# A change to a kernel

A Trainium2 kernel in raw Bass. Each change is traced through the code before it is run; then its result is given, and at the end why.

## The inputs

The reference program's inputs, by name, type and shape:

~~~text
dense_ctx: float32 [2048, 16]
ids: int32 [2048, 39]
tbl_0: float32 [125000, 64]
tbl_1: float32 [1000, 64]
tbl_2: float32 [1250, 64]
tbl_3: float32 [1000, 64]
tbl_4: float32 [125000, 64]
tbl_5: float32 [125000, 64]
tbl_6: float32 [1250, 64]
tbl_7: float32 [12500, 64]
tbl_8: float32 [12500, 64]
tbl_9: float32 [12500, 64]
tbl_10: float32 [1000, 64]
tbl_11: float32 [1250, 64]
tbl_12: float32 [1000, 64]
tbl_13: float32 [12500, 64]
tbl_14: float32 [12500, 64]
tbl_15: float32 [1250, 64]
tbl_16: float32 [1000, 64]
tbl_17: float32 [12500, 64]
tbl_18: float32 [1250, 64]
tbl_19: float32 [1000, 64]
tbl_20: float32 [1000, 64]
tbl_21: float32 [1000, 64]
tbl_22: float32 [1250, 64]
tbl_23: float32 [1000, 64]
tbl_24: float32 [1000, 64]
tbl_25: float32 [12500, 64]
tbl_26: float32 [1250, 64]
tbl_27: float32 [1000, 64]
tbl_28: float32 [1000, 64]
tbl_29: float32 [1000, 64]
tbl_30: float32 [1000, 64]
tbl_31: float32 [1000, 64]
tbl_32: float32 [1000, 64]
tbl_33: float32 [1000, 64]
tbl_34: float32 [1250, 64]
tbl_35: float32 [12500, 64]
tbl_36: float32 [1000, 64]
tbl_37: float32 [1000, 64]
tbl_38: float32 [1000, 64]
W_top1: float32 [757, 512]
b_top1: float32 [512]
W_top2: float32 [512, 256]
b_top2: float32 [256]
W_top3: float32 [256, 1]
~~~

## The kernel

This version passes the check below. Parts that the changes do not touch are left out, as marked.

~~~python
from contextlib import ExitStack
import concourse.bass as bass
from concourse import mybir
ALU = mybir.AluOpType
ACT = mybir.ActivationFunctionType
AX = mybir.AxisListType
F32 = mybir.dt.float32
BF16 = mybir.dt.bfloat16
F32R = mybir.dt.float32r
I32 = mybir.dt.int32
P = 128
BATCH = 2048
CHUNK = 512
CHUNKS = BATCH // CHUNK
TILES = CHUNK // P
DIM = 64
FIELDS = 39
DENSE = 16
VOCAB = [125000, 1000, 1250, 1000, 125000, 125000, 1250, 12500, 12500, 12500, 1000, 1250, 1000, 12500, 12500,
         1250, 1000, 12500, 1250, 1000, 1000, 1000, 1250, 1000, 1000, 12500, 1250, 1000, 1000, 1000, 1000,
         1000, 1000, 1000, 1250, 12500, 1000, 1000, 1000]
SHELVES = 125
W8, W10, WMID = 8, 10, 100
F8 = [f for f in range(FIELDS) if VOCAB[f] == SHELVES * W8]
F10 = [f for f in range(FIELDS) if VOCAB[f] == SHELVES * W10]
EARLY = F8 + F10
MIDDLE = [f for f in range(FIELDS) if VOCAB[f] == SHELVES * WMID]
LARGE = [f for f in range(FIELDS) if VOCAB[f] > SHELVES * WMID]
NE, NA, NB = len(EARLY), len(MIDDLE), len(LARGE)
NL = NA + NB
ORDER = EARLY + MIDDLE + LARGE
SUMMED = (1, 4, 5, 5)
NMID = max(SUMMED)
ROW_SUMMED = (1, 3)
PAIR_SUMMED = tuple(m for m in range(NMID) if m not in ROW_SUMMED)
LANE = 32
PER_GROUP = P // LANE
GROUPS = NE // PER_GROUP
GROUP_W = [W8 if ORDER[g * PER_GROUP] in F8 else W10 for g in range(GROUPS)]
G8 = GROUP_W.count(W8)
BATCHES = [(0, 3), (3, G8), (G8, GROUPS)]
PARTS = 3
PAIR_ROWS = 16
PIECES = 4
STAGES = 4
STAGE_COLS = PAIR_ROWS * WMID
SLOT_COLS = WMID // PIECES
SLOT_HALVES = [(0, 13), (13, SLOT_COLS)]
LANE_PLAN = [[0, 1, 6], [2, 3, 6], [4, 5]]
ONE_ROW = 3 * LANE + PARTS * NA
RE = 3 * LANE
NQ = 2 * NB
NBCOL = NQ + DENSE + 1
RB = PARTS * NBCOL
KCH = 6
KROWS = [126, 126, 126, 126, 126, P]
SELECTS = ["FE", 0, 1, 2, "FL", 3, 4, "F5", 5]
SEL_ROWS = {"FE": 126, 0: 126, 1: 126, 2: 126, "FL": 126, 3: 126, 4: 126, "F5": P, 5: P}
SEL_DEPTH = {"FE": RE, 0: RE, 1: RE, 2: RE, "FL": P, 3: P, 4: RE, "F5": P, 5: RB}
H1, H2 = 512, 256
M1, M2 = H1 // P, H2 // P
ROUND = 12582912.0
C_PART, C_J8, C_J10, C_INV, C_OFF, C_NEGW, C_B2 = range(7)
O_W3 = C_B2 + M2
O_BAND = O_W3 + M2 * LANE
BAND = 2 * PAIR_ROWS + LANE - 2
NFC = O_BAND + BAND
O_ID = 0
O_LANES = O_ID + P
O_SUM = O_LANES + GROUPS * P
O_SEL = O_SUM + 8 * LANE
O_SLOT = O_SEL + len(SELECTS) * P
NBC = O_SLOT + WMID
HOTS = 8
ROW_RING = 2 * TILES
ZS, ZRING = 3, 4
SPREAD_FIELDS = {0: NE, 1: 4 * PER_GROUP}
SPREAD = [(c, f) for c in (0, 1) for f in list(range(SPREAD_FIELDS[c])) + list(range(NE, NE + SUMMED[c]))]
SLOT_SPREAD = 2
SLOTS_BY_DVE = (4, 5, 6)
def mid_row(c, i):
    return c * LANE + NE + i if i < 4 else NE + SUMMED[0] + sum(max(n - 4, 0) for n in SUMMED[:c]) + i - 4
def build_tower(nc, ids_rows, ids_cols, dense_rows, early_tabs, mid_tabs, gathered, w1, w2, fconst, bconst, out):
    with ExitStack() as ctx:
        def sb(name, shape, dt):
            return ctx.enter_context(nc.sbuf_tensor(name, shape, dt))
        def ps(name):
            return ctx.enter_context(nc.psum_tensor(name, [P, CHUNK], F32))
        def sem(name):
            return ctx.enter_context(nc.semaphore(name))
        shelf_dram = nc.dram_tensor("shelf_scratch", (CHUNKS, LANE, CHUNK), BF16, kind="Internal").ap()
        slot_dram = nc.dram_tensor("slot_scratch", (PER_GROUP, CHUNKS, LANE // PER_GROUP, CHUNK), BF16, kind="Internal").ap()
        fc = sb("fc", [P, NFC], F32)
        bc = sb("bc", [P, NBC], BF16)
        shelf_h = sb("shelf_h", [P, CHUNK], BF16)
        slot_h = sb("slot_h", [P, CHUNK], BF16)
        idc = sb("idc", [P, CHUNKS * TILES, NL], I32)
        mid_shelf = sb("mid_shelf", [P, CHUNKS * TILES, NMID], F32)
        mid_slot = sb("mid_slot", [P, CHUNKS * TILES, NMID], F32)
        stage = sb("stage", [P, STAGES, STAGE_COLS], F32)
        tparts = sb("tparts", [P, NE, LANE], BF16)
        trest = sb("trest", [P, 3 * PER_GROUP * W8], F32)
        mid_rest = sb("mid_rest", [P, WMID], F32)
        mid_sums = sb("mid_sums", [P, max(len(ROW_SUMMED), 1), WMID], F32)
        mparts = sb("mparts", [P, NMID, PARTS, WMID], BF16)
        mid_picked = sb("mid_picked", [P, 2, NMID, WMID], F32)
        hots = sb("hots", [P, HOTS, PER_GROUP, CHUNK], BF16)
        mid_hots = sb("mid_hots", [P, NMID, CHUNK], BF16)
        slot_b = sb("slot_b", [P, GROUPS, CHUNK], BF16)
        picked = sb("picked", [P, GROUPS, CHUNK], BF16)
        rows = sb("rows", [P, ROW_RING, NL, DIM], F32)
        asum = sb("asum", [P, TILES, NA], F32)
        arest = sb("arest", [P, TILES, NA], F32)
        aparts = sb("aparts", [P, TILES, P], BF16)
        bsum = sb("bsum", [P, TILES, NQ], F32)
        brest = sb("brest", [P, TILES, NQ], F32)
        bparts = sb("bparts", [P, CHUNKS * TILES, PARTS, NBCOL], BF16)
        dense = sb("dense", [P, CHUNKS * TILES, DENSE + 1], F32)
        s = sb("s", [P, 2, CHUNK], BF16)
        s_b = sb("s_b", [P, CHUNK], BF16)
        factors = sb("factors", [P, 3, CHUNK], F32)
        z = sb("z", [P, ZS, CHUNK], F32)
        z_hi = sb("z_hi", [P, ZRING, CHUNK], F32R)
        z_lo = sb("z_lo", [P, ZRING, CHUNK], F32R)
        w1_hi = sb("w1_hi", [P, KCH, H1], F32R)
        w1_lo = sb("w1_lo", [P, KCH, H1], F32R)
        w2_hi = sb("w2_hi", [P, M1, H2], F32R)
        w2_lo = sb("w2_lo", [P, M1, H2], F32R)
        h1_hi = sb("h1_hi", [P, M1, CHUNK], F32R)
        h1_lo = sb("h1_lo", [P, M1, CHUNK], F32R)
        h2 = sb("h2", [P, M2, CHUNK], F32)
        y_sb = sb("y_sb", [P, CHUNKS, P], F32)
        w1_early = rows[:, TILES:, :, :].rearrange("p t k d -> p (t k d)")[:, 0:(KCH - 1) * H1]
        w1_raw = [w1_early[:, k * H1:(k + 1) * H1] for k in range(KCH - 1)] + [y_sb[:, :, :].rearrange("p c n -> p (c n)")]
        w2_raw = h2[:, :, :].rearrange("p a (k n) -> p (a k) n", n=H2)
        idr = z[:, 0, :].bitcast(I32)
        shelf_f = z[:, 1, :]
        ident = bc[:, O_ID:O_ID + P]
        slots = bc[:, O_SLOT:NBC]
        ph = [ps(f"ph{m}") for m in range(M1)]
        G0, G1, S0, S1 = ps("g0"), ps("g1"), ps("s0"), ps("s1")
        SEL_BANKS = [S0, S1]
        ids_in = sem("ids_in")
        fc_in = sem("fc_in")
        bc1_in = sem("bc1_in")
        bc2_in = sem("bc2_in")
        bc3_in = sem("bc3_in")
        idc_in = sem("idc_in")
        dense_in = sem("dense_in")
        w1_in = sem("w1_in")
        w1_last_in = sem("w1_last_in")
        w2_in = sem("w2_in")
        stage_in = [sem(f"stage_in{i}") for i in range(STAGES)]
        hots_in = [sem(f"hots_in{i}") for i in range(HOTS)]
        mid_hots_in = sem("mid_hots_in")
        slots_in = [sem(f"slots_in{n}") for n in range(PER_GROUP)]
        shelf_out = sem("shelf_out")
        slot_out = sem("slot_out")
        rows_a_in = [sem(f"rows_a_in{t}") for t in range(ROW_RING)]
        rows_b_in = [sem(f"rows_b_in{t}") for t in range(ROW_RING)]
        y_out = sem("y_out")
        cleared = sem("cleared")
        ids_calc = sem("ids_calc")
        shelf_ready = sem("shelf_ready")
        slot_ready = sem("slot_ready")
        mid_ids_calc = sem("mid_ids_calc")
        dense_calc = sem("dense_calc")
        table_calc = sem("table_calc")
        mid_calc = sem("mid_calc")
        a_calc = sem("a_calc")
        b_calc = sem("b_calc")
        w1_rounded = sem("w1_rounded")
        w1_split = sem("w1_split")
        w2_rounded = sem("w2_rounded")
        w2_split = sem("w2_split")
        shelf_spread = sem("shelf_spread")
        shelf_copied = sem("shelf_copied")
        slot_spread = sem("slot_spread")
        slot_copied = sem("slot_copied")
        slot_copied_dve = sem("slot_copied_dve")
        table_summed = sem("table_summed")
        mid_summed = sem("mid_summed")
        rows_summed = sem("rows_summed")
        hot_ready = sem("hot_ready")
        mid_hot_ready = sem("mid_hot_ready")
        looked_up = sem("looked_up")
        picked_ready = sem("picked_ready")
        lanes_summed = sem("lanes_summed")
        early_ready = sem("early_ready")
        mid_looked_up = sem("mid_looked_up")
        mid_picked_ready = sem("mid_picked_ready")
        a_summed = sem("a_summed")
        b_summed = sem("b_summed")
        a_turned = sem("a_turned")
        b_turned = sem("b_turned")
        late_a_ready = sem("late_a_ready")
        late_b_ready = sem("late_b_ready")
        selected = sem("selected")
        factor_ready = sem("factor_ready")
        z_ready = sem("z_ready")
        z_high_ready = sem("z_high_ready")
        z_low_ready = sem("z_low_ready")
        l1_done = sem("l1_done")
        h1_done = sem("h1_done")
        h1_high_ready = sem("h1_high_ready")
        h1_low_ready = sem("h1_low_ready")
        l2_done = sem("l2_done")
        h2_ready = sem("h2_ready")
        y_done = sem("y_done")
        y_ready = sem("y_ready")
        def spread_count(c, f):
            return SPREAD.index((c, f)) + 1
        def slot_count(c, g):
            return c * GROUPS + g + 1 - sum(c > 0 or x < g for x in SLOTS_BY_DVE)
        def spread_group(c, g):
            return c < 2 and g * PER_GROUP < SPREAD_FIELDS[c]
        def hot_loads(c, g):
            u = c * GROUPS + g
            return sum(not spread_group(v // GROUPS, v % GROUPS) for v in range(u % HOTS, u + 1, HOTS))
        def mid_picks(c, t, a):
            return sum(SUMMED[:c]) * TILES + t * SUMMED[c] + a
        def mid_loads(c):
            return 16 * sum(1 + (SUMMED[x] > 4) for x in range(2, c + 1))
        def rows_a(c):
            return 16 * sum(NA - SUMMED[x] for x in range(c % 2, c + 1, 2))
        def rows_b(c):
            return 16 * NB * (c // 2 + 1)
        def selects(c, which):
            return c * len(SELECTS) + SELECTS.index(which) + 1
        block = ctx.enter_context(nc.Block())
        @block.sync
        def _(sp):
            def load_ids():
                sp.dma_start(idr, ids_rows).then_inc(ids_in, 16)
            def load_dense():
                sp.dma_start(dense[:, :, :], dense_rows).then_inc(dense_in, 16)
            def load_select():
                sp.dma_start(bc[:, O_SUM:], bconst[:, O_SUM:]).then_inc(bc3_in, 16)
            def load_lanes():
                sp.dma_start(bc[:, O_LANES:O_SUM], bconst[:, O_LANES:O_SUM]).then_inc(bc2_in, 16)
            def load_table(b, q):
                n, w = b * PIECES + q, early_tabs[b].shape[1] // (STAGES * PAIR_ROWS - 1)
                if n >= STAGES:
                    sp.wait_ge(table_summed, n - STAGES + 1)
                a, e = q * PAIR_ROWS * w, min((q + 1) * PAIR_ROWS * w, early_tabs[b].shape[1])
                sp.dma_start(stage[:, q, 0:e - a], early_tabs[b][:, a:e]).then_inc(stage_in[q], 16)
            def load_middle(m, q):
                if m == 0:
                    sp.wait_ge(table_summed, (len(BATCHES) - 1) * PIECES + q + 1)
                elif m - 1 in ROW_SUMMED:
                    sp.wait_ge(rows_summed, 2 * (ROW_SUMMED.index(m - 1) * PIECES + q + 1))
                else:
                    sp.wait_ge(mid_summed, PAIR_SUMMED.index(m - 1) * PIECES + q + 1)
                a, e = q * STAGE_COLS, min((q + 1) * STAGE_COLS, mid_tabs[m].shape[1])
                sp.dma_start(stage[:, q, 0:e - a], mid_tabs[m][:, a:e]).then_inc(stage_in[q], 16)
            def load_weights():
                sp.dma_start(w1_early, w1[:, 0:(KCH - 1) * H1]).then_inc(w1_in, 16)
                sp.dma_start(w1_raw[KCH - 1], w1[:, (KCH - 1) * H1:]).then_inc(w1_last_in, 16)
            def load_weights2():
                sp.dma_start(w2_raw, w2).then_inc(w2_in, 16)
            def store_ids():
                sp.wait_ge(slot_ready, 1)
                sp.dma_start(shelf_dram.rearrange("c f n -> (c f) n"), shelf_h[:, :]).then_inc(shelf_out, 16)
                for lane in range(PER_GROUP):
                    sp.dma_start(slot_dram[lane].rearrange("c g n -> (c g) n"), slot_h[lane:P:PER_GROUP, :]
                                 ).then_inc(slot_out, 16)
            def load_shelves(c, g):
                u = c * GROUPS + g
                sp.wait_ge(looked_up, u - HOTS + 1)
                sp.wait_ge(shelf_out, 16)
                sp.dma_start(hots[:, u % HOTS, :, :],
                             shelf_dram[c:c + 1, g * PER_GROUP:(g + 1) * PER_GROUP, :]
                             .rearrange("c f n -> c (f n)").partition_broadcast(P)).then_inc(hots_in[u % HOTS], 16)
            def load_mid_shelves(c):
                if SUMMED[c - 1]:
                    sp.wait_ge(mid_looked_up, (4, 8, 12, 16)[c - 1])
                sp.wait_ge(shelf_out, 16)
                n = min(SUMMED[c], 4)
                sp.dma_start(mid_hots[:, 0:n, :],
                             shelf_dram[c:c + 1, NE:NE + n, :]
                             .rearrange("c f n -> c (f n)").partition_broadcast(P)).then_inc(mid_hots_in, 16)
                if SUMMED[c] > 4:
                    a = mid_row(c, 4)
                    sp.dma_start(mid_hots[:, 4:SUMMED[c], :],
                                 shelf_dram[0:1, a:a + SUMMED[c] - 4, :]
                                 .rearrange("c f n -> c (f n)").partition_broadcast(P)).then_inc(mid_hots_in, 16)
            def load_slots(c):
                sp.wait_ge(picked_ready, c * GROUPS)
                sp.wait_ge(slot_out, 16 * PER_GROUP)
                for lane in range(PER_GROUP):
                    sp.dma_start(slot_b[lane * LANE:(lane + 1) * LANE, :, :],
                                 slot_dram[lane, c:c + 1, 0:GROUPS, :].partition_broadcast(LANE)).then_inc(slots_in[lane], 16)
            def store_y(c):
                sp.wait_ge(y_ready, c + 1)
                sp.dma_start(out[c * TILES:(c + 1) * TILES, :], y_sb[0:P:LANE, c, :]).then_inc(y_out, 16)
            load_ids()
            load_table(0, 0)
            load_table(0, 1)
            load_table(0, 2)
            load_table(0, 3)
            load_lanes()
            load_table(1, 0)
            load_table(1, 1)
            load_table(1, 2)
            load_table(1, 3)
            load_table(2, 0)
            load_table(2, 1)
            load_table(2, 2)
            load_table(2, 3)
            load_select()
            load_weights()
            load_weights2()
            store_ids()
            load_dense()
            load_middle(0, 0)
            load_middle(0, 1)
            load_middle(0, 2)
            load_middle(0, 3)
            load_middle(1, 0)
            load_middle(1, 1)
            load_middle(1, 2)
            load_middle(1, 3)
            load_middle(2, 0)
            load_middle(2, 1)
            load_middle(2, 2)
            load_middle(2, 3)
            load_shelves(1, 4)
            load_shelves(1, 5)
            load_shelves(1, 6)
            load_middle(3, 0)
            load_middle(3, 1)
            load_middle(3, 2)
            load_middle(3, 3)
            load_middle(4, 0)
            load_middle(4, 1)
            load_middle(4, 2)
            load_middle(4, 3)
            load_shelves(2, 0)
            load_shelves(2, 1)
            load_shelves(2, 2)
            load_shelves(2, 3)
            load_shelves(2, 4)
            load_shelves(2, 5)
            load_shelves(2, 6)
            load_slots(2)
            load_mid_shelves(2)
            load_shelves(3, 0)
            load_shelves(3, 1)
            load_shelves(3, 2)
            load_shelves(3, 3)
            load_mid_shelves(3)
            load_slots(3)
            load_shelves(3, 4)
            load_shelves(3, 5)
            load_shelves(3, 6)
            store_y(0)
            store_y(1)
            store_y(2)
            store_y(3)
            sp.wait_ge(y_out, 16 * CHUNKS)
        @block.gpsimd
        def _(pool):
            def fetch_a(c, t):
                n = c * TILES + t
                if c == 1 and t == 0:
                    pool.wait_ge(w1_split, KCH - 1)
                if c >= 2:
                    pool.wait_ge(a_summed, n - ROW_RING + 1)
                for i in range(SUMMED[c], NA):
                    pool.indirect_dma_start(rows[:, n % ROW_RING, i, :], None, gathered[i],
                                            bass.IndirectOffsetOnAxis(ap=idc[:, n, i:i + 1], axis=0)
                                            ).then_inc(rows_a_in[n % ROW_RING], 16)
            def fetch_b(c, t):
                n = c * TILES + t
                if c >= 2:
                    pool.wait_ge(b_summed, n - ROW_RING + 1)
                for i in range(NA, NL):
                    pool.indirect_dma_start(rows[:, n % ROW_RING, i, :], None, gathered[i],
                                            bass.IndirectOffsetOnAxis(ap=idc[:, n, i:i + 1], axis=0)
                                            ).then_inc(rows_b_in[n % ROW_RING], 16)
            pool.memset(tparts[:, :, :], 0.0)
            pool.memset(aparts[:, :, 0:ONE_ROW], 0.0)
            pool.memset(aparts[:, :, ONE_ROW:], 1.0)
            pool.memset(bparts[:, :, :, :], 0.0).then_inc(cleared, 1)
            pool.wait_ge(idc_in, 16)
            for c in range(CHUNKS):
                for t in range(TILES):
                    fetch_a(c, t)
                for t in range(TILES):
                    fetch_b(c, t)
        @block.vector
        def _(dve):
            def ids():
                dve.wait_ge(ids_in, 16)
                dve.wait_ge(fc_in, 16)
                dve.tensor_scalar(shelf_f, idr, fc[:, C_INV:C_INV + 1], fc[:, C_OFF:C_OFF + 1], ALU.mult,
                                  ALU.add).then_inc(ids_calc, 1)
                dve.wait_ge(ids_calc, 1)
                dve.tensor_scalar(shelf_h[:, :], shelf_f, ROUND, ROUND, ALU.add, ALU.subtract).then_inc(shelf_ready, 1)
                dve.wait_ge(shelf_ready, 1)
                dve.scalar_tensor_tensor(out=slot_h[:, :], in0=shelf_h[:, :], scalar=fc[:, C_NEGW:C_NEGW + 1],
                                         in1=idr, op0=ALU.mult, op1=ALU.add).then_inc(slot_ready, 1)
            def mid_ids():
                dve.wait_ge(idc_in, 16)
                dve.tensor_scalar(mid_shelf[:, :, :], idc[:, :, 0:NMID], 1.0 / WMID, 0.5 / WMID - 0.5, ALU.mult,
                                  ALU.add).then_inc(mid_ids_calc, 1)
                dve.wait_ge(mid_ids_calc, 1)
                dve.tensor_scalar(mid_shelf[:, :, :], mid_shelf[:, :, :], ROUND, ROUND, ALU.add,
                                  ALU.subtract).then_inc(mid_ids_calc, 1)
                dve.wait_ge(mid_ids_calc, 2)
                dve.scalar_tensor_tensor(out=mid_slot[:, :, :], in0=mid_shelf[:, :, :], scalar=-float(WMID),
                                         in1=idc[:, :, 0:NMID], op0=ALU.mult, op1=ALU.add).then_inc(mid_ids_calc, 1)
            def split(value, rest, part, calc, base):
                dve.tensor_copy(part(0), value).then_inc(calc, 1)
                dve.wait_ge(calc, base + 1)
                dve.tensor_tensor(rest, value, part(0), ALU.subtract).then_inc(calc, 1)
                dve.wait_ge(calc, base + 2)
                dve.tensor_copy(part(1), rest).then_inc(calc, 1)
                dve.wait_ge(calc, base + 3)
                dve.tensor_tensor(part(2), rest, part(1), ALU.subtract).then_inc(calc, 1)
            def split_dense():
                dve.wait_ge(dense_in, 16)
                dve.wait_ge(cleared, 1)
                split(dense[:, :, :], dense[:, :, :], lambda i: bparts[:, :, i, NQ:], dense_calc, 0)
            def split_tables(b):
                g, e = BATCHES[b]
                fa, fb, w = g * PER_GROUP, e * PER_GROUP, GROUP_W[g]
                n = (fb - fa) * w
                dve.wait_ge(cleared, 1)
                dve.wait_ge(table_summed, (b + 1) * PIECES)
                split(ph[b][0:SHELVES, 0:n].rearrange("p (f w) -> p f w", w=w),
                      trest[0:SHELVES, 0:n].rearrange("p (f w) -> p f w", w=w),
                      lambda i: tparts[0:SHELVES, fa:fb, i * w:(i + 1) * w], table_calc, 4 * b)
            def row_sum(m, q, x):
                n = ROW_SUMMED.index(m)
                a, e = SLOT_HALVES[x]
                dve.wait_ge(stage_in[q], 16 * (len(BATCHES) + m + 1))
                dve.tensor_reduce(mid_sums[0:SHELVES, n, q * SLOT_COLS + a:q * SLOT_COLS + e],
                                  stage[0:SHELVES, q, a * DIM:e * DIM].rearrange("p (w d) -> p w d", d=DIM), AX.X,
                                  ALU.add).then_inc(rows_summed, 1)
            def split_rows(m):
                n = ROW_SUMMED.index(m)
                dve.wait_ge(rows_summed, 2 * (n + 1) * PIECES)
                split(mid_sums[0:SHELVES, n, :], mid_rest[0:SHELVES, :],
                      lambda i: mparts[0:SHELVES, m, i, :], mid_calc, 4 * m)
            def split_mid(m, bank):
                dve.wait_ge(mid_summed, (PAIR_SUMMED.index(m) + 1) * PIECES)
                split(bank[0:SHELVES, 0:WMID], mid_rest[0:SHELVES, :],
                      lambda i: mparts[0:SHELVES, m, i, :], mid_calc, 4 * m)
            def split_w1(k):
                dve.wait_ge(w1_rounded, k + 1)
                dve.tensor_tensor(w1_lo[:, k, :], w1_raw[k], w1_hi[:, k, :].bitcast(F32),
                                  ALU.subtract).then_inc(w1_split, 1)
            def split_w2():
                dve.wait_ge(w2_rounded, 1)
                dve.tensor_tensor(w2_lo[:, :, :], w2_raw, w2_hi[:, :, :].bitcast(F32),
                                  ALU.subtract).then_inc(w2_split, 1)
            def hot(c, g):
                u = c * GROUPS + g
                if spread_group(c, g):
                    dve.wait_ge(shelf_copied, spread_count(c, (g + 1) * PER_GROUP - 1))
                else:
                    dve.wait_ge(hots_in[u % HOTS], 16 * hot_loads(c, g))
                dve.tensor_scalar(hots[0:SHELVES, u % HOTS, :, :], hots[0:SHELVES, u % HOTS, :, :],
                                  fc[0:SHELVES, C_PART:C_PART + 1], None, ALU.is_equal).then_inc(hot_ready, 1)
            def mid_hot(c):
                if c < 2:
                    dve.wait_ge(shelf_copied, spread_count(c, NE + SUMMED[c] - 1))
                else:
                    dve.wait_ge(mid_hots_in, mid_loads(c))
                dve.tensor_scalar(mid_hots[0:SHELVES, 0:SUMMED[c], :], mid_hots[0:SHELVES, 0:SUMMED[c], :],
                                  fc[0:SHELVES, C_PART:C_PART + 1], None, ALU.is_equal).then_inc(mid_hot_ready, 1)
            def slot_copy(c, g, bank):
                dve.wait_ge(slot_spread, c * GROUPS + g + 1)
                dve.tensor_copy(slot_b[:, g, :], bank[:, :]).then_inc(slot_copied_dve, 1)
            def pick(c, g, bank):
                if c == 0 and g in SLOTS_BY_DVE:
                    dve.wait_ge(slot_copied_dve, SLOTS_BY_DVE.index(g) + 1)
                elif c < SLOT_SPREAD:
                    dve.wait_ge(slot_copied, slot_count(c, g))
                elif g == 0:
                    for lane in range(PER_GROUP):
                        dve.wait_ge(slots_in[lane], 16 * (c - SLOT_SPREAD + 1))
                if c and g == 0:
                    dve.wait_ge(lanes_summed, c)
                dve.wait_ge(looked_up, c * GROUPS + g + 1)
                j = C_J8 if GROUP_W[g] == W8 else C_J10
                dve.scalar_tensor_tensor(out=picked[:, g, :], in0=slot_b[:, g, :], scalar=fc[:, j:j + 1],
                                         in1=bank[:, :], op0=ALU.is_equal, op1=ALU.mult).then_inc(picked_ready, 1)
            def mid_pick(c, t, a, b, bank, n):
                dve.wait_ge(mid_ids_calc, 3)
                dve.wait_ge(bc3_in, 16)
                if c and t == 0 and a == 0:
                    dve.wait_ge(a_calc, 4 * c)
                dve.wait_ge(mid_looked_up, n)
                for i in range(a, b):
                    dve.scalar_tensor_tensor(out=mid_picked[:, n % 2, i, :], in0=slots,
                                             scalar=mid_slot[:, c * TILES + t, i:i + 1],
                                             in1=bank[:, (i - a) * WMID:(i - a + 1) * WMID], op0=ALU.is_equal,
                                             op1=ALU.mult, accum_out=asum[:, t, i:i + 1]
                                             ).then_inc(mid_picked_ready, 1)
            def sum_a(c, t):
                slot, n = (c * TILES + t) % ROW_RING, SUMMED[c]
                dve.wait_ge(rows_a_in[slot], rows_a(c))
                dve.tensor_reduce(asum[:, t, n:NA], rows[:, slot, n:NA, :], AX.X, ALU.add).then_inc(a_summed, 1)
            def sum_b(c, t):
                slot = (c * TILES + t) % ROW_RING
                dve.wait_ge(rows_b_in[slot], rows_b(c))
                dve.tensor_reduce(bsum[:, t, 0:NB], rows[:, slot, NA:, :], AX.X, ALU.add).then_inc(b_summed, 1)
            def split_a(c):
                dve.wait_ge(cleared, 1)
                dve.wait_ge(a_summed, (c + 1) * TILES)
                if SUMMED[c]:
                    dve.wait_ge(mid_picked_ready, mid_picks(c, TILES, 0))
                if c:
                    dve.wait_ge(a_turned, c)
                split(asum[:, :, :], arest[:, :, :], lambda i: aparts[:, :, RE + i * NA:RE + (i + 1) * NA], a_calc, 4 * c)
            def split_b(c):
                dve.wait_ge(b_summed, (c + 1) * TILES)
                dve.tensor_tensor(bsum[:, :, NB:NB + 2], bsum[:, :, 0:1].to_broadcast([P, TILES, 2]), bsum[:, :, 1:3],
                                  ALU.mult).then_inc(b_calc, 1)
                dve.tensor_tensor(bsum[:, :, NB + 2:NQ], bsum[:, :, 1:2], bsum[:, :, 2:3], ALU.mult
                                  ).then_inc(b_calc, 1)
                dve.wait_ge(b_calc, 6 * c + 2)
                tiles = slice(c * TILES, (c + 1) * TILES)
                split(bsum[:, :, :], brest[:, :, :], lambda i: bparts[:, tiles, i, 0:NQ], b_calc, 6 * c + 2)
            def multiply(c, k):
                n = c * KCH + k
                f = 0 if k < 3 else 1 if k < 5 else 2
                at = selects(c, k)
                if n >= ZS:
                    dve.wait_ge(z_low_ready, n - ZS + 1)
                dve.wait_ge(factor_ready, c * 3 + f + 1)
                dve.wait_ge(selected, at)
                dve.tensor_tensor(z[0:KROWS[k], n % ZS, :], factors[0:KROWS[k], f, :],
                                  SEL_BANKS[(at - 1) % 2][0:KROWS[k], :], ALU.mult).then_inc(z_ready, 1)
            def z_low(c, k):
                n = c * KCH + k
                dve.wait_ge(z_high_ready, n + 1)
                dve.tensor_tensor(z_lo[0:KROWS[k], n % ZRING, :], z[0:KROWS[k], n % ZS, :],
                                  z_hi[0:KROWS[k], n % ZRING, :].bitcast(F32), ALU.subtract).then_inc(z_low_ready, 1)
            def h1_low(c, m):
                dve.wait_ge(h1_high_ready, c * M1 + m + 1)
                dve.scalar_tensor_tensor(out=h1_lo[:, m, :], in0=ph[m][:, :], scalar=0.0,
                                         in1=h1_hi[:, m, :].bitcast(F32), op0=ALU.max, op1=ALU.subtract
                                         ).then_inc(h1_low_ready, 1)
            mid_ids()
            ids()
            hot(0, 0)
            split_tables(0)
            pick(0, 0, G1)
            sum_a(0, 0)
            hot(0, 1)
            split_tables(1)
            slot_copy(0, 4, G1)
            hot(0, 2)
            pick(0, 1, G0)
            slot_copy(0, 5, G1)
            hot(0, 3)
            pick(0, 2, G0)
            hot(0, 4)
            pick(0, 3, G1)
            sum_a(0, 1)
            split_tables(2)
            hot(0, 5)
            pick(0, 4, G1)
            slot_copy(0, 6, G0)
            pick(0, 5, G1)
            hot(0, 6)
            split_w1(0)
            split_w1(1)
            split_w1(2)
            pick(0, 6, G0)
            split_w1(3)
            split_w2()
            sum_a(0, 2)
            split_w1(4)
            mid_hot(0)
            split_w1(5)
            split_dense()
            multiply(0, 0)
# ... lines 582 to 778 left out
        def _(act):
            def shelf_copy(c, f, bank):
                act.wait_ge(shelf_spread, spread_count(c, f))
                if f < NE:
                    u = c * GROUPS + f // PER_GROUP
                    if u >= HOTS:
                        act.wait_ge(looked_up, u - HOTS + 1)
                    to = hots[:, u % HOTS, f % PER_GROUP, :]
                else:
                    if c and f - NE < SUMMED[0]:
                        act.wait_ge(mid_looked_up, (4, 8, 12, 16)[0])
                    to = mid_hots[:, f - NE, :]
                act.copy(to, bank[:, :]).then_inc(shelf_copied, 1)
            def slot_copy(c, g, bank):
                act.wait_ge(slot_spread, c * GROUPS + g + 1)
                if c:
                    act.wait_ge(picked_ready, (c - 1) * GROUPS + g + 1)
                act.copy(slot_b[:, g, :], bank[:, :]).then_inc(slot_copied, 1)
            def round_w1(k):
                act.wait_ge(w1_in if k < KCH - 1 else w1_last_in, 16)
                act.copy(w1_hi[:, k, :], w1_raw[k]).then_inc(w1_rounded, 1)
            def round_w2():
                act.wait_ge(w2_in, 16)
                act.copy(w2_hi[:, :, :], w2_raw).then_inc(w2_rounded, 1)
            def early_copy(c, bank):
                act.wait_ge(lanes_summed, c + 1)
                if c > 1:
                    act.wait_ge(selected, selects(c - 2, "F5"))
                act.copy(s[0:RE, c % 2, :], bank[0:RE, :]).then_inc(early_ready, 1)
            def late_a(c, bank):
                act.wait_ge(a_turned, c + 1)
                if c > 1:
                    act.wait_ge(selected, selects(c - 2, "F5"))
                act.copy(s[RE:P, c % 2, :], bank[RE:P, :]).then_inc(late_a_ready, 1)
            def late_b(c, bank):
                act.wait_ge(b_turned, c + 1)
                if c:
                    act.wait_ge(selected, selects(c - 1, 5))
                act.copy(s_b[0:RB, :], bank[0:RB, :]).then_inc(late_b_ready, 1)
            def factor(c, which):
                f = {"FE": 0, "FL": 1, "F5": 2}[which]
                at, n = selects(c, which), SEL_ROWS[which]
                act.wait_ge(selected, at)
                if c:
                    act.wait_ge(z_ready, (c - 1) * KCH + (3, 5, 6)[f])
                act.copy(factors[0:n, f, :], SEL_BANKS[(at - 1) % 2][0:n, :]).then_inc(factor_ready, 1)
            def z_high(c, k):
                n = c * KCH + k
                act.wait_ge(z_ready, n + 1)
                if n >= ZRING:
                    cb, kb = divmod(n - ZRING, KCH)
                    if kb == KCH - 1:
                        act.wait_ge(h1_done, (cb + 1) * M1)
                    else:
                        act.wait_ge(l1_done, cb * (KCH - 1) + kb + 1)
                act.copy(z_hi[0:KROWS[k], n % ZRING, :], z[0:KROWS[k], n % ZS, :]).then_inc(z_high_ready, 1)
            def h1_high(c, m):
                act.wait_ge(h1_done, c * M1 + m + 1)
                if c:
                    act.wait_ge(l2_done, c * M2)
                act.activation(h1_hi[:, m, :], ph[m][:, :], ACT.Relu).then_inc(h1_high_ready, 1)
            def h2_relu(c, m):
                act.wait_ge(l2_done, c * M2 + m + 1)
                if c:
                    act.wait_ge(y_done, c)
                else:
                    act.wait_ge(w2_split, 1)
                act.activation(h2[:, m, :], ph[m][:, :], ACT.Relu, bias=fc[:, C_B2 + m:C_B2 + m + 1]
                               ).then_inc(h2_ready, 1)
            def y_copy(c):
                act.wait_ge(y_done, c + 1)
                if c == 0:
                    act.wait_ge(w1_split, KCH)
                act.copy(y_sb[:, c, :], ph[1][:, 0:P]).then_inc(y_ready, 1)
# ... lines 853 to 1000 left out
        def _(pe):
            def spread(c, f, bank):
                row = c * LANE + f
                pe.matmul(bank[:, :], ident[:, row:row + 1].to_broadcast([P, P]), shelf_h[:, :], start=True,
                          stop=True).then_inc(shelf_spread, 1)
            def spread_slots(c, g, bank):
                if c == 0 and g == 0:
                    pe.wait_ge(bc2_in, 16)
                a = c * LANE
                pe.matmul(bank[:, :], bc[a:a + LANE, O_LANES + g * P:O_LANES + (g + 1) * P],
                          slot_h[a:a + LANE, :], start=True, stop=True).then_inc(slot_spread, 1)
            def sum_pairs(bank, q, w):
                for r in range(PIECES):
                    x = q * PIECES + r
                    band = fc[:, O_BAND + 2 * (PAIR_ROWS - 1 - x):O_BAND + 2 * (PAIR_ROWS - 1 - x) + LANE]
                    for j in range(4):
                        if x == PAIR_ROWS - 1 and j == 3:
                            continue
                        mm = pe.matmul(bank[j * LANE:(j + 1) * LANE, 0:w], band,
                                       stage[:, q, (r * 4 + j) * w:(r * 4 + j + 1) * w], start=(x == 0),
                                       stop=(x == PAIR_ROWS - 1 or (j == 3 and x == PAIR_ROWS - 2)))
                return mm
            def table_sum(b, q):
                g, e = BATCHES[b]
                if b == 0 and q == 0:
                    pe.wait_ge(fc_in, 16)
                pe.wait_ge(stage_in[q], 16 * (b + 1))
                sum_pairs(ph[b], q, (e - g) * PER_GROUP * GROUP_W[g]).then_inc(table_summed, 1)
            def mid_sum(m, q, bank):
                pe.wait_ge(stage_in[q], 16 * (len(BATCHES) + m + 1))
                sum_pairs(bank, q, WMID).then_inc(mid_summed, 1)
            def look(c, g, bank):
                if c == 0:
                    pe.wait_ge(table_calc, 4 * (BATCHES.index(next(b for b in BATCHES if b[0] <= g < b[1])) + 1))
                pe.wait_ge(hot_ready, c * GROUPS + g + 1)
                for lane in range(PER_GROUP):
                    mm = pe.matmul(bank[lane * LANE:(lane + 1) * LANE, :],
                                   tparts[0:SHELVES, g * PER_GROUP + lane, :],
                                   hots[0:SHELVES, (c * GROUPS + g) % HOTS, lane, :], start=True, stop=True)
                mm.then_inc(looked_up, 1)
# ... lines 1041 to 1054 left out
            def mid_look(c, t, a, b, bank):
                pe.wait_ge(mid_hot_ready, sum(n > 0 for n in SUMMED[:c + 1]))
                pe.wait_ge(mid_calc, 4 * b)
                for i in range(a, b):
                    for part in range(PARTS):
                        mm = pe.matmul(bank[:, (i - a) * WMID:(i - a + 1) * WMID],
                                       mid_hots[0:SHELVES, i, t * P:(t + 1) * P], mparts[0:SHELVES, i, part, :],
                                       start=(part == 0), stop=(part == PARTS - 1))
                mm.then_inc(mid_looked_up, 1)
            def turn_a(c, bank):
                pe.wait_ge(a_calc, 4 * (c + 1))
                for t in range(TILES):
                    mm = pe.matmul(bank[:, t * P:(t + 1) * P], aparts[:, t, :], ident, start=True, stop=True)
                mm.then_inc(a_turned, 1)
            def turn_b(c, bank):
                pe.wait_ge(dense_calc, 4)
                pe.wait_ge(b_calc, 6 * (c + 1))
                for t in range(TILES):
                    mm = pe.matmul(bank[0:RB, t * P:(t + 1) * P],
                                   bparts[:, c * TILES + t, :, :].rearrange("p a f -> p (a f)"), ident, start=True,
                                   stop=True)
                mm.then_inc(b_turned, 1)
            def sel(c, which):
                at = selects(c, which) - 1
                x = SELECTS.index(which)
                if at >= 2:
                    before = SELECTS[(at - 2) % len(SELECTS)]
                    cb = (at - 2) // len(SELECTS)
                    if before in ("FE", "FL", "F5"):
                        pe.wait_ge(factor_ready, cb * 3 + ["FE", "FL", "F5"].index(before) + 1)
                    else:
                        pe.wait_ge(z_ready, cb * KCH + before + 1)
                else:
                    pe.wait_ge(shelf_copied, NE + SUMMED[0])
                if which == 5:
                    pe.wait_ge(late_b_ready, c + 1)
                else:
                    pe.wait_ge(early_ready, c + 1)
                    if SEL_DEPTH[which] == P:
                        pe.wait_ge(late_a_ready, c + 1)
                n, d = SEL_ROWS[which], SEL_DEPTH[which]
                rhs = s_b[0:d, :] if which == 5 else s[0:d, c % 2, :]
                pe.matmul(SEL_BANKS[at % 2][0:n, :], bc[0:d, O_SEL + x * P:O_SEL + x * P + n], rhs, start=True,
                          stop=True).then_inc(selected, 1)
            def L1(c, k, x):
                m = (3, 2, 0, 1)[x] if k == 0 else x
                n, zi = KROWS[k], (c * KCH + k) % ZRING
                if k == 0:
                    if c == 0:
                        pe.wait_ge(early_ready, 1)
                        pe.wait_ge(table_calc, 4 * len(BATCHES))
                    elif m >= 2:
                        pe.wait_ge(h1_low_ready, (c - 1) * M1 + m + 1)
                    elif m == 0:
                        pe.wait_ge(h2_ready, (c - 1) * M2 + 1)
                    else:
                        pe.wait_ge(y_ready, c)
                if x == 0:
# ... lines 1113 to 1121 left out
                if k == KCH - 1:
                    mm.then_inc(h1_done, 1)
                elif x == M1 - 1:
                    mm.then_inc(l1_done, 1)
            def L2(c, k, m):
                if m == 0:
# ... lines 1128 to 1130 left out
                    if k == 0:
                        pe.wait_ge(h1_low_ready, c * M1 + 1)
                elif k == 0:
                    pe.wait_ge(h1_low_ready, c * M1 + 2)
                hi, lo = w2_hi[:, k, m * P:(m + 1) * P], w2_lo[:, k, m * P:(m + 1) * P]
# ... lines 1136 to 1142 left out
            def y(c):
                pe.wait_ge(h2_ready, (c + 1) * M2)
                for m in range(M2):
                    for j in range(TILES):
                        mm = pe.matmul(ph[1][j * LANE:(j + 1) * LANE, 0:P],
                                       fc[:, O_W3 + m * LANE:O_W3 + (m + 1) * LANE], h2[:, m, j * P:(j + 1) * P],
                                       start=(m == 0), stop=(m == M2 - 1))
                mm.then_inc(y_done, 1)
# ... lines 1151 to 1582 left out
def _tiles(np):
    early, mid, large = list(range(NE)), list(range(NE, NE + NA)), list(range(NE + NA, FIELDS))
    def oriented(fields, step):
        for turn in range(len(fields)):
            order = fields[turn:] + fields[:turn]
            taken = {f: [] for f in order}
            for n, f in enumerate(order):
                taken[f] += order[n + 1:]
                while len(taken[f]) % step:
                    other = taken[f].pop()
                    taken[other].insert(0, f)
            if all(len(v) % step == 0 for v in taken.values()):
                return taken
        raise ValueError("no such orientation")
# ... lines 1597 to 1613 left out
def _w1_rows(np):
    index = {pair: n for n, pair in enumerate(zip(*(x.tolist() for x in np.triu_indices(FIELDS, k=1))))}
    rows, dense = [], len(index)
    for tile in _tiles(np):
        here = []
        for pair in tile:
            if pair is None:
                here.append(dense)
                dense += 1
            else:
                here.append(index[tuple(sorted((ORDER[pair[0]], ORDER[pair[1]])))])
        rows.append(here + [-1] * (P - len(here)))
    return np.array(rows)
def _s_row(f, part):
    if f >= NE:
        return RE + part * NA + f - NE
    g, lane = divmod(f, PER_GROUP)
    if g == GROUPS - 1:
        return (lane // 2) * LANE + 2 * PARTS * PER_GROUP + part * 2 + lane % 2
    return (g // 2) * LANE + (g % 2) * PARTS * PER_GROUP + part * PER_GROUP + lane
def _shape_constants(np):
# ... lines 1635 to 1640 left out
    for row in range(P):
        f = row % LANE
        w = VOCAB[ORDER[f]] // SHELVES if f < NE else WMID
        fconst[row, C_INV] = 1.0 / w
        fconst[row, C_OFF] = 0.5 / w - 0.5
# ... lines 1646 to 1664 left out
    def choose(which, row, f):
        x = O_SEL + SELECTS.index(which) * P + row
        for part in range(PARTS):
            if which != 5:
                bconst[_s_row(f, part), x] = 1
            else:
                bconst[part * NBCOL + f, x] = 1
    for row in range(126):
# ... lines 1673 to 1679 left out
    for row, pair in enumerate(tiles[5]):
        if pair is not None and pair[0] < NE + NA:
            choose("F5", row, pair[0])
            choose(5, row, pair[1] - NE - NA)
        else:
            bconst[ONE_ROW, O_SEL + SELECTS.index("F5") * P + row] = 1
            choose(5, row, NB + extra)
            extra += 1
    bconst[:, O_SLOT:] = np.arange(WMID)
    return fconst, bconst
def kernel(**inputs):
# ... lines 1691 to 1695 left out
    def dram(name, a):
        a = np.ascontiguousarray(a)
        arrays[name] = a
        return nc.dram_tensor(name, a.shape, mybir.dt.from_np(a.dtype), kind="ExternalInput").ap()
    ids = np.asarray(inputs["ids"])
    by_field = np.zeros((P, CHUNK), ids.dtype)
    for c in range(CHUNKS):
        part = ids[c * CHUNK:(c + 1) * CHUNK]
        by_field[c * LANE:c * LANE + NE] = part[:, EARLY].T
        for i in range(SUMMED[c]):
            by_field[mid_row(c, i)] = part[:, MIDDLE[i]]
    by_row = ids[:, MIDDLE + LARGE].reshape(BATCH // P, P, NL).transpose(1, 0, 2)
    dense = np.asarray(inputs["dense_ctx"])
    dense = np.concatenate([dense, np.ones((BATCH, 1), dense.dtype)], axis=1)
    dense = dense.reshape(BATCH // P, P, DENSE + 1).transpose(1, 0, 2)
    def table(f):
        return np.asarray(inputs[f"tbl_{f}"])
    def paired(fields):
        w = VOCAB[fields[0]] // SHELVES
        a = np.concatenate([table(f).reshape(SHELVES, w, DIM) for f in fields], axis=1)
        a = np.concatenate([a, np.zeros((P - SHELVES,) + a.shape[1:], a.dtype)])
        a = a.reshape(4, PAIR_ROWS, 2, len(fields) * w, DIM).transpose(2, 4, 1, 0, 3)
        return a.reshape(P, 4 * PAIR_ROWS, -1)[:, 0:4 * PAIR_ROWS - 1].reshape(P, -1)
    early_tabs = [dram(f"early_{b}", paired(EARLY[g * PER_GROUP:e * PER_GROUP])) for b, (g, e) in enumerate(BATCHES)]
    def shelved(f):
        a = table(f).reshape(SHELVES, -1)
        return np.concatenate([a, np.zeros((P - SHELVES, a.shape[1]), a.dtype)])
    mid_tabs = [dram(f"middle_{m}", shelved(MIDDLE[m]) if m in ROW_SUMMED else paired([MIDDLE[m]])) for m in range(NMID)]
    gathered = [dram(f"tab_{f}", table(f)) for f in MIDDLE + LARGE]
    w1 = np.concatenate([np.asarray(inputs["W_top1"]), np.asarray(inputs["b_top1"]).reshape(1, -1)])
# ... lines 1726 to 1731 left out
    out = nc.dram_tensor("out", (CHUNKS * TILES, P), F32, kind="ExternalOutput").ap()
# ... lines 1733 to 1738 left out
~~~

## The check

Each version is built for the chip and then run in the instruction-level simulator with its race detector on. The run must end, and the outputs must be finite and agree with the reference within bounds. A version can fail by a data race, a semaphore race, a deadlock, NaN or inf, wrong values, a read of memory that it has not written, or a refusal by the build. The simulator fills memory that was never written with NaN and refuses most reads of bytes that still belong to an earlier tile. The race detector takes semaphore waits and drains, with what follows from them, as order. Queue order serves between TensorE's matmuls and transposes, except in the row-tile case below; on another engine it does not order a compute instruction's write after an earlier compute instruction's read, whatever the distance. It also counts as data races, when nothing orders them, two engines on one PSUM bank and 32-partition quadrant, reads included; two matmuls from different row tiles of one tiling mode into one bank and quadrant; and two Pool instructions in which different Q7 cores both read or both write the same 16 partitions, the cores being counted from each operand's start partition. A wait on an engine's compute instruction covers its earlier compute instructions. Most reads of SBUF or PSUM bytes last written under another tensor's name are refused, padding included.

## Change 1, to the kernel above

~~~diff
--- before.py
+++ after.py
@@ -360,6 +360,18 @@
             sp.wait_ge(y_out, 16 * CHUNKS)
         @block.gpsimd
         def _(pool):
+            def ahead_landed(c, t, kind, flying):
+                n = c * TILES + t
+                if t:
+                    of, n = kind, n - 1
+                elif kind == "b":
+                    of, n = "a", n + TILES - 1
+                else:
+                    of, c, n = "b", c - 1, n - 1
+                if of == "a":
+                    pool.wait_ge(rows_a_in[n % ROW_RING], rows_a(c) - 16 * flying)
+                else:
+                    pool.wait_ge(rows_b_in[n % ROW_RING], rows_b(c) - 16 * flying)
             def fetch_a(c, t):
                 n = c * TILES + t
                 if c == 1 and t == 0:
@@ -367,6 +379,10 @@
                 if c >= 2:
                     pool.wait_ge(a_summed, n - ROW_RING + 1)
                 for i in range(SUMMED[c], NA):
+                    if i - SUMMED[c] >= 2:
+                        pool.wait_ge(rows_a_in[n % ROW_RING], rows_a(c - 2) + 16 * (i - SUMMED[c] - 1))
+                    elif n:
+                        ahead_landed(c, t, "a", 1 - (i - SUMMED[c]))
                     pool.indirect_dma_start(rows[:, n % ROW_RING, i, :], None, gathered[i],
                                             bass.IndirectOffsetOnAxis(ap=idc[:, n, i:i + 1], axis=0)
                                             ).then_inc(rows_a_in[n % ROW_RING], 16)
@@ -375,6 +391,10 @@
                 if c >= 2:
                     pool.wait_ge(b_summed, n - ROW_RING + 1)
                 for i in range(NA, NL):
+                    if i - NA >= 2:
+                        pool.wait_ge(rows_b_in[n % ROW_RING], rows_b(c - 2) + 16 * (i - NA - 1))
+                    else:
+                        ahead_landed(c, t, "b", 1 - (i - NA))
                     pool.indirect_dma_start(rows[:, n % ROW_RING, i, :], None, gathered[i],
                                             bass.IndirectOffsetOnAxis(ap=idc[:, n, i:i + 1], axis=0)
                                             ).then_inc(rows_b_in[n % ROW_RING], 16)
~~~

### Trace

1. The diff, hunk by hunk.
   - Hunk 1 adds `ahead_landed(c, t, kind, flying)` on the Pool queue. It waits on `rows_a_in` or `rows_b_in` of the preceding batch of gathers, at its full count less `16 * flying`.
   - Hunk 2 (`fetch_a`) adds a wait before each gather: from the third on, on the tile's own `rows_a_in[n % ROW_RING]`; for the first two, `ahead_landed`, skipped when `n` is 0.
   - Hunk 3 (`fetch_b`) does the same with `rows_b_in`.
   - No buffer, shape, bank, index or increment changes.

2. Constants. MIDDLE holds fields 7, 8, 9, 13, 14, 17, 25 and 35, so NA = 8. LARGE holds 0, 4 and 5, so NB = 3 and NL = 11. SUMMED = (1, 4, 5, 5), TILES = 4, ROW_RING = 8. The gathers per tile on the `a` side are 7, 4, 3, 3 for c = 0..3, and 3 on the `b` side.

3. Do the base counts work for c - 2 below zero? `rows_a(-2)` runs over `range(0, -1, 2)`, which is empty, giving 0. `rows_a(-1)` runs over `range(1, 0, 2)`, also 0. `rows_b(-2)` is 48 * (-1 + 1) = 0, and `rows_b(-1)` is 48 * (-1 + 1) = 0. For c = 2, `rows_a(0)` = 112 and `rows_b(0)` = 48; for c = 3, `rows_a(1)` = 64 and `rows_b(1)` = 48. These are the earlier totals of the same slots, so the bases are right.

4. Can a new wait ask for more than has been issued? At c = 0, t = 0, gathers i = 1 and 2 go out unthrottled. At i = 3 the wait is `rows_a_in[0] >= 0 + 16 * 1`, with 32 issued. At i = 7 it is 16 * 5 = 80, with 96 issued. At c = 0, t = 1, i = 1 takes `of = "a"`, n = 0 and waits for 112 - 16 = 96, then i = 2 waits for 112; all seven are already issued. For `fetch_b(0, 0)`, `of = "a"`, n = 0 + 3 = 3, again 96 and 112. At c = 1, t = 0 of `a`, c becomes 0 and n = 3, so `rows_b_in[3]` is asked for 32 and then 48. At c = 3, t = 3 of `a`, i = 7 waits on slot 7 for 64 + 16 = 80, with 96 issued. Every threshold is at least one gather below, or equal to, what is issued earlier on the same queue.

5. Could the added waits close a cycle through `a_summed`, `b_summed` or `w1_split`? They depend only on gathers already issued, which need nothing from another engine to finish. The DVE's `sum_a` and `sum_b` still wait for the full totals, which still arrive. No hang follows from the printed lines.

6. Does the slot reuse remain guarded? `a_summed >= n - ROW_RING + 1` and its `b` twin are untouched, and precede the new waits. The gather destinations and `idc` reads are unchanged, with `idc_in` waited at 16. Data accesses gain order and lose none. The final consumer waits, such as `rows_a_in[0] >= 112` for `sum_a(0, 0)`, need all seven gathers, so values and data order hold.

7. Which increments can meet the new partial waits? Take c = 0, t = 0. The gathers i = 1 and i = 2 both carry `.then_inc(rows_a_in[n % ROW_RING], 16)` on slot 0's semaphore, with no wait between them: `elif n` is false for n = 0. The next line is `pool.wait_ge(rows_a_in[0], 16)`. With both in flight, the total may reach 16 from gather 1, from gather 2, or from single increments of both. The Trainium skill's DMA page states that each of the 16 engines posts its own +1, that two DMAs in flight sharing one semaphore can satisfy an intermediate count before the earlier one has landed, and that there should be one semaphore per in-flight slot. Being on one Pool queue does not order their completion.

8. Is the ambiguity closed by what follows? At i = 4 the wait is 32 while gathers 1, 2 and 3 have been issued. The passed wait at 16 did not prove gather 1 done, so any two of three may supply 32. The ambiguity carries on to 80 of 96. Only `ahead_landed(..., 0)`, asking for 112, demands everything. Its sibling with `flying = 1` asks for 96 of 112, which is again any mixture.

9. The `b` side repeats it. At `fetch_b(0, 0)`, i = 8 and 9 are issued on `rows_b_in[0]`; i = 10 waits for `0 + 16 * 1`, met by either of the two. The `ahead_landed` case at `rows_b_in[3] >= 32` of 48 is the same shape.

10. Does the previous code ever wait in this way on DMA increments? Checked through their guards: `load_table` reissues on `stage_in[q]` only after `table_summed`, which follows the earlier load's wait; `load_shelves` reissues only after `looked_up`; `slot_out` is awaited at 16 * 4 and `y_out` at 64, the full sums; `mid_loads(2)` = 32 covers both loads issued. Each is a count reached only when all outstanding increments are in. So the new partial waits are of a new kind, and the unordered pair is not excused by any printed line.

11. Weighing. Space, legality, values, data order and progress hold. What remains is that the throttle's intermediate thresholds sit on a semaphore with several unordered DMAs outstanding. The earliest is `rows_a_in[0] >= 16` before gather i = 3 of the first tile, present on every schedule since nothing separates the first two gathers. Although nobody consumes data on the strength of that wait, it is by its own definition a wait that different increments can meet. The forecast is a semaphore race, with a small chance that the detector takes completion of gathers on one Pool queue as ordered.

Verdict before the run: it fails with a semaphore race (chance of passing: 14 in 100).

### Result

The version failed with a semaphore race.

~~~text
SemaphoreRace: Pool (I-220) waits for semaphore $129 rows_a_in0 >= 16, which can be met by Pool (I-214) (incremented it to 16) and also by Pool (I-217) (incremented it to 32): on hardware the wait may pass after either.
~~~

## Trying a fix

Step 7 found it: I-214 and I-217 are gathers 1 and 2 on `rows_a_in0`, I-220 its wait for 16. Every Pool wait must count all gathers issued on its semaphore, so gathers go in pairs; the `b` waits and both `flying = 1` waits need it too.

~~~diff
--- before.py
+++ after.py
@@ -380,8 +380,8 @@
                     pool.wait_ge(a_summed, n - ROW_RING + 1)
                 for i in range(SUMMED[c], NA):
-                    if i - SUMMED[c] >= 2:
-                        pool.wait_ge(rows_a_in[n % ROW_RING], rows_a(c - 2) + 16 * (i - SUMMED[c] - 1))
-                    elif n:
-                        ahead_landed(c, t, "a", 1 - (i - SUMMED[c]))
+                    if i > SUMMED[c] and (i - SUMMED[c]) % 2 == 0:
+                        pool.wait_ge(rows_a_in[n % ROW_RING], rows_a(c - 2) + 16 * (i - SUMMED[c]))
+                    elif n and i == SUMMED[c]:
+                        ahead_landed(c, t, "a", 0)
                     pool.indirect_dma_start(rows[:, n % ROW_RING, i, :], None, gathered[i],
                                             bass.IndirectOffsetOnAxis(ap=idc[:, n, i:i + 1], axis=0)
@@ -392,8 +392,8 @@
                     pool.wait_ge(b_summed, n - ROW_RING + 1)
                 for i in range(NA, NL):
-                    if i - NA >= 2:
-                        pool.wait_ge(rows_b_in[n % ROW_RING], rows_b(c - 2) + 16 * (i - NA - 1))
-                    else:
-                        ahead_landed(c, t, "b", 1 - (i - NA))
+                    if i > NA and (i - NA) % 2 == 0:
+                        pool.wait_ge(rows_b_in[n % ROW_RING], rows_b(c - 2) + 16 * (i - NA))
+                    elif i == NA:
+                        ahead_landed(c, t, "b", 0)
                     pool.indirect_dma_start(rows[:, n % ROW_RING, i, :], None, gathered[i],
                                             bass.IndirectOffsetOnAxis(ap=idc[:, n, i:i + 1], axis=0)
~~~

The first tile now waits for 32, 64 and 96 with exactly that much issued; the next batch waits for 112. Every later increment on the semaphore is issued after the wait, and at most two gathers are in flight, as the change wanted. The risk is a wrong base or a stall, but `rows_a(c - 2)` and `rows_b(c - 2)` equal the slot's earlier total, and no threshold exceeds what is issued. A pass is very likely. Chance of passing: 94 in 100.

The patched version passed the check.

The run confirms that waits on everything issued are accepted; neither hunk was run alone, and the patched version was not run on a chip. The patch cures the fault and keeps two gathers as the limit. It gives up refilling when one of two lands. "must count all gathers issued" is too strong: an increment ordered after the counted ones is also safe. Nor does counting all of them force the gathers into pairs: with two alternating semaphores, each gather waiting for the earlier one on its own semaphore and both awaited by `sum_a` and `sum_b`, every Pool wait would count all that was issued on its semaphore and that overlap would stay (not run).

## Why change 1 failed

A wait for part of a DMA semaphore's total is sound only if each increment it does not count is ordered after the wait or after the counted increments. The message applies this to gathers on the Pool queue; the Trainium skill's DMA page supports it, since two DMAs in flight on one semaphore can fill an intermediate count between them.

Before the change, the printed code waited on this semaphore in `sum_a` alone, for the slot's full total.

By the printed code a chip would not compute wrongly: `sum_a` and `sum_b` still wait for full totals, and `a_summed` and `b_summed` still guard reuse. Only the throttle would be looser than intended (not run).

The trace in hindsight. Step 7 decided it. Recounted: 112 and 64 for `rows_a`, 48 for `rows_b`, 80 of 96 at i = 7, and 80 of 96 at c = 3, t = 3 all hold.

Step 1 is false where hunk 3 "does the same with `rows_b_in`": `fetch_b` has a plain `else:` with no skip at n = 0, and at t = 0 its `ahead_landed` waits on `rows_a_in`. Step 4 used the right version.

The result settles step 11's doubt: gathers on one Pool queue are not taken as completing in order. The other partial waits in steps 8 and 9 were not reported, as the message names a single wait. The patched version has none of them: its Pool waits on `rows_a_in` and `rows_b_in` ask for all that has been issued there. No deciding step rested on left-out lines.

To carry over. When a change adds a wait on part of a DMA semaphore's total to limit transfers in flight, count the increments already issued to it: if more are outstanding than the threshold needs, and nothing orders them among themselves, different DMAs can meet the wait.
